# A change to a kernel

A Trainium2 kernel in raw Bass. Each change is traced through the code before it is run; then its result is given, and at the end why.

## The inputs

From the reference program:

~~~python
kernel_name = 'mk_prb_d1_jaxref_r4_e43d69'
_drawn_inputs = setup_inputs
def setup_inputs(seed: int=0):
    np.random.seed(seed)
    _w = jnp.asarray
    def _L0_attn_setup():
        import jax, jax.numpy as jnp
        import numpy as np
        import math
        D_MODEL = 256
        NUM_HEADS = 16
        D_HEAD = D_MODEL // NUM_HEADS
        N_FREQ = D_HEAD // 2 + 1
        COMPRESSION_RATIO = 0.5
        def _spectral_filter(t, mask):
            tf = jnp.fft.rfft(t, axis=-1)
            tf = tf * mask
            return jnp.fft.irfft(tf, n=t.shape[-1], axis=-1).astype(t.dtype)
        key = jax.random.key(seed)
        k_x, k_qkv, k_out, k_b, k_m = jax.random.split(key, 5)
        B, S = (2, 512)
        x = jax.random.normal(k_x, (B, S, D_MODEL), dtype=jnp.float32)
        w_qkv = jax.random.normal(k_qkv, (D_MODEL, 3 * D_MODEL), dtype=jnp.float32) / math.sqrt(D_MODEL)
        w_out = jax.random.normal(k_out, (D_MODEL, D_MODEL), dtype=jnp.float32) / math.sqrt(D_MODEL)
        b_out = jax.random.normal(k_b, (D_MODEL,), dtype=jnp.float32) * 0.01
        init_logit = math.log(COMPRESSION_RATIO / (1.0 - COMPRESSION_RATIO))
        mask_logits = init_logit + 0.1 * jax.random.normal(k_m, (N_FREQ,), dtype=jnp.float32)
        return {'x': x, 'w_qkv': w_qkv, 'w_out': w_out, 'b_out': b_out, 'mask_logits': mask_logits}
    _L0_attn_in = _L0_attn_setup()
    def _L0_ffn_setup():
        import jax, jax.numpy as jnp
        import numpy as np
        import math
        BETA = 0.9
        THRESHOLD = 1.0
        NUM_STEPS = 5
        ALPHA = 2.0
        @jax.custom_vjp
        def spike_fn(u):
            return (u > 0).astype(u.dtype)
        def _spike_fwd(u):
            return (spike_fn(u), u)
        def _spike_bwd(u, g):
            s = jnp.pi / 2.0 * ALPHA * u
            return (g * (ALPHA / 2.0) / (1.0 + s * s),)
        spike_fn.defvjp(_spike_fwd, _spike_bwd)
        key = jax.random.key(seed)
        k1, k2, k3 = jax.random.split(key, 3)
        n_embd = 256
        x = jax.random.normal(k1, (4, 512, n_embd), dtype=jnp.float32)
        W_fc = jax.random.normal(k2, (4 * n_embd, n_embd), dtype=jnp.float32) / math.sqrt(n_embd)
        W_proj = jax.random.normal(k3, (n_embd, 4 * n_embd), dtype=jnp.float32) / math.sqrt(4 * n_embd)
        return {'x': x, 'W_fc': W_fc, 'W_proj': W_proj}
    _L0_ffn_in = _L0_ffn_setup()
    _d = {'L0_attn_x': _L0_attn_in['x'], 'L0_attn_w_qkv': _L0_attn_in['w_qkv'], 'L0_attn_w_out': _L0_attn_in['w_out'], 'L0_attn_b_out': _L0_attn_in['b_out'], 'L0_attn_mask_logits': _L0_attn_in['mask_logits'], 'L0_ffn_W_fc': _L0_ffn_in['W_fc'], 'L0_ffn_W_proj': _L0_ffn_in['W_proj']}
    _x0 = _d['L0_attn_x']
    _d['L0_attn_x'] = jax.random.normal(jax.random.fold_in(jax.random.key(seed), 1), (2, 2048, 256), dtype=_x0.dtype)
    del _x0
    return _d
def setup_inputs(seed=0):
    import zlib
    import numpy as np
    out = dict(_drawn_inputs(seed))
    spreads = {}
    factors = {'L0_attn_b_out': 7.009, 'L0_attn_mask_logits': 35.705}
    for name, (base, spread) in spreads.items():
        noise = np.random.default_rng([zlib.crc32(name.encode()), seed]).standard_normal(out[name].shape)
        drawn = base * np.exp(spread * noise) if base else spread * noise
        out[name] = jnp.asarray(drawn.astype(out[name].dtype))
    for name, factor in factors.items():
        out[name] = (out[name] * factor).astype(out[name].dtype)
    return out
~~~

## The kernel

This version passes the check below. Parts that the changes do not touch are left out, as marked.

~~~python
from contextlib import ExitStack
import numpy as np
import concourse.bass as bass
from concourse import mybir
P = 128
B, S, D = 2, 2048, 256
H, DH = 16, 16
F = 4 * D
NF = DH // 2 + 1
TOK = B * S
KC = D // P
NT = TOK // P
TB = S // P
BLK = 512
NB = TOK // BLK
KT = BLK // P
QB = 2 * H * DH // P
FC = F // P
HALF = S // 2
ROWS = 4 * DH + 2
UNITS = 2 * TB
STEPS = 2 * TB
LEAD = 8
FIRST_MAX = 2 * (UNITS - LEAD)
ALONE = STEPS * (B * H - 1) + LEAD
LAG = 2
WARM = 10
FIRST = 6
PS = 4
QK_BANKS = 2
PIECE = 6 * 16
USES = 3
STACK = 6 * 16
SIDE = 4 * DH
SPIKES = 5
BETA = 0.9
EPS = 1e-5
SCALE = float(DH) ** -0.5
# ... lines 39 to 41 left out
ALU = mybir.AluOpType
ACT = mybir.ActivationFunctionType
AX = mybir.AxisListType.X
def build(nc, x, wqk, wv, wout, bout, logits, wfc, wproj, basis, eye, out):
    with ExitStack() as ctx:
        def sb(name, shape, dt=F32):
            return ctx.enter_context(nc.sbuf_tensor(name, shape, dt))
        def sem(name):
            return ctx.enter_context(nc.semaphore(name))
        qk_dram = nc.dram_tensor("qk_scratch", [2, H, 2, DH, TOK], F32, kind="Internal").ap()
        zero_dram = nc.dram_tensor("zero_scratch", [2, S], F32, kind="Internal").ap()
# ... lines 53 to 55 left out
        counts = sb("counts", [P, NT, D], BF16)
        qst = [sb(f"qst{i}", [ROWS, S], F32R) for i in range(2)]
        kst = [sb(f"kst{i}", [ROWS, S], F32R) for i in range(2)]
        qup = sb("qup", [P, S], F32R)
        kup = [sb(f"kup{i}", [P, HALF], F32R) for i in range(2)]
        probs = sb("probs", [P, PS, HALF])
        vst = [sb(f"vst{i}", [P, TB, 32]) for i in range(2)]
        wfc_sb = sb("wfc_sb", [P, KC, F])
# ... lines 64 to 73 left out
        o_turned = [sb(f"o_turned{i}", [P, D]) for i in range(2)]
        pmax = sb("pmax", [P, TB, 4])
        nmax = sb("nmax", [P, 8])
        shift = sb("shift", [P, 32])
# ... lines 78 to 87 left out
        hilo = [[t.rearrange("p (c t) -> p c t", c=2) for t in
                 (probs[:, 2, :], probs[:, 3, :], relu_sb[:, :, :].rearrange("p f t -> p (f t)"),
                  hid_sb[:, :, :].rearrange("p f t -> p (f t)"))],
                [attnT[:, 1, w * HALF:(w + 1) * HALF].rearrange("p (c t) -> p c t", c=2) for w in range(QB)]]
        early = counts[:, :, :].bitcast(F32).rearrange("p a b -> p (a b)")
        basis_sb = early[:, 0:NF * P].rearrange("p (f e) -> p f e", f=NF)
        at = NF * P
        wqk_raw = early[:, at:at + QB * D].rearrange("p (b d) -> p b d", b=QB)
        at += QB * D
        wqk_sb = early[:, at:at + KC * QB * P].rearrange("p (c e) -> p c e", c=KC)
        at += KC * QB * P
        wv_sb = early[:, at:at + KC * D].rearrange("p (c e) -> p c e", c=KC)
        at += KC * D
        filter_sb = early[:, at:at + P]
        assert at + 2 * P <= NT * D // 2
        filter_acc = [filter_sb, early[:, at + P:at + 2 * P]]
        ends = [xnT[:, t // 4, (t % 4) * KT * D:(t % 4 + 1) * KT * D].rearrange("p (k d) -> p k d", k=KT) for t in range(NB)]
        ring = ctx.enter_context(nc.psum_tensor("ring", [P, 3, HALF], F32))
        banks = ctx.enter_context(nc.psum_tensor("banks", [P, 2, BLK], F32))
        po, misc = banks[:, 0, :], banks[:, 1, :]
        even_slot, max_slot, odd_slot = (ring[:, k, :] for k in range(3))
        def first_part(n):
            if n < 2 * TB:
                return n % TB // 2, n // TB * 2 + n % 2
            return n // 4, n % 4
        def score_slot(g):
            if g >= ALONE:
                return ring[:, (2 * ALONE + g - ALONE) % 3, :]
            return ring[:, (4 * (g // 2) + g % 2) % 3, :]
        def unit_slot(g):
            return ring[:, (4 * (g // 2) + 2 + g % 2) % 3, :]
        mx = max_slot.rearrange("p (c e) -> p c e", c=2)
        proj_end = [ring[:, k, :].rearrange("p (k d) -> p k d", k=KT) for k in range(3)]
        ident_in = sem("ident_in")
        logits_in = sem("logits_in")
        const_in = sem("const_in")
        wfc_in = sem("wfc_in")
        wproj_in = sem("wproj_in")
        late_in = sem("late_in")
        preset = sem("preset")
        zero_out = sem("zero_out")
        filt_act = sem("filt_act")
        filt_dve = sem("filt_dve")
        fold_done = sem("fold_done")
        fold_taken = sem("fold_taken")
        x_landed = [sem(f"x_landed{i}") for i in range(2)]
        first_x = [sem(f"first_x{k}") for k in range(KT)]
        ln_step = sem("ln_step")
        var_ready = sem("var_ready")
        std_ready = sem("std_ready")
        ln_done = sem("ln_done")
        tr_done = sem("tr_done")
        xb_ready = sem("xb_ready")
        xnt_copied = sem("xnt_copied")
        qk_ready = sem("qk_ready")
        hi_ready = sem("hi_ready")
        lo_done = sem("lo_done")
        stored = [[sem(f"stored{i}_{k}") for k in range(2)] for i in range(QB)]
        v_ready = sem("v_ready")
        v_taken = sem("v_taken")
        first_in = [sem(f"first_in{i}") for i in range(2)]
        stack_in = [sem(f"stack_in{i}") for i in range(2)]
        blank_in = sem("blank_in")
        qup_in = [sem(f"qup_in{i}") for i in range(2)]
        kup_in = [sem(f"kup_in{i}") for i in range(2)]
        mx_ready = sem("mx_ready")
        mx_taken = sem("mx_taken")
        max_step = sem("max_step")
        shift_split = sem("shift_split")
        shift_blank = sem("shift_blank")
        shift_turned = sem("shift_turned")
        shift_in = sem("shift_in")
        score_ready = sem("score_ready")
        exp_done = sem("exp_done")
        pv_done = sem("pv_done")
        vst_ready = sem("vst_ready")
        po_taken = sem("po_taken")
        misc_full = sem("misc_full")
        misc_taken = sem("misc_taken")
        den_ready = sem("den_ready")
        normalised = sem("normalised")
        squared = sem("squared")
        lif_step = sem("lif_step")
        lif_done = sem("lif_done")
        o_blank = sem("o_blank")
        out_turned = sem("out_turned")
        out_moved = [[sem(f"out_moved{b}_{half}") for half in range(2)] for b in range(B)]
# ... lines 175 to 182 left out
        def use(i, k):
            return USES * i + 2 + k
        DOWN, UP_A, UP_B = range(USES)
        def qk_psum(w):
            return banks[:, w % QK_BANKS, :]
        block = ctx.enter_context(nc.Block())
        @block.sync
        def _(sp):
# ... lines 191 to 199 left out
            for r in range(2):
                for c in range(2):
                    sp.dma_start(zero_dram[r:r + 1, c * HALF:(c + 1) * HALF],
                                 probs[0:1, 3, :]).then_inc(zero_out, 16)
            def store_block(t):
                for w in range(QB):
                    g = w % 2
                    sp.wait_ge(lo_done, QB * t + w + 1 + QK_BANKS)
                    for part in range(2):
                        dst = qk_dram[w // 2, g * 8:(g + 1) * 8, part, :, t * BLK:(t + 1) * BLK]
                        sp.dma_start(dst, hilo[t % 2][w][:, part, :]).then_inc(stored[w][t % 2], 16)
            def load_stack(h, b):
                tok = slice(b * S, (b + 1) * S)
                for part in range(2):
                    for dup in range(2):
                        r = (2 * part + dup) * DH
                        sp.dma_start(qst[b][r:r + DH, :].bitcast(F32), qk_dram[0, h, part, :, tok]).then_inc(stack_in[b], 16)
                for dup in range(2):
                    r = dup * 2 * DH
                    src = qk_dram[1, h, :, :, tok].rearrange("r d t -> (r d) t")
                    sp.dma_start(kst[b][r:r + 2 * DH, :].bitcast(F32), src).then_inc(stack_in[b], 16)
            def load_upper_keys(h, b):
                for dup in range(2):
                    r = SIDE + dup * 2 * DH
                    src = qk_dram[1, h, :, :, b * S:(b + 1) * S].rearrange("r d (u c e) -> (r d) u c e", u=2, c=2)
                    sp.dma_start(kup[b][r:r + 2 * DH, :].rearrange("p (u e) -> p u e", u=2).bitcast(F32),
                                 src[:, :, 1, :]).then_inc(kup_in[b], 16)
            def load_upper_queries(h, b, half):
                cols = slice(half * HALF, (half + 1) * HALF)
                for part in range(2):
                    for dup in range(2):
                        r = SIDE + (2 * part + dup) * DH
                        src = qk_dram[0, h, part, :, b * S + half * HALF:b * S + (half + 1) * HALF]
                        sp.dma_start(qup[r:r + DH, cols].bitcast(F32), src).then_inc(qup_in[half], 16)
            def store_shift(n, b, half):
                sp.wait_ge(shift_turned, n + 1)
                cols = slice(half * HALF, (half + 1) * HALF)
                dst = qst[b][4 * DH:ROWS, cols].rearrange("r (t j q) -> r t j q", j=4, q=32)
                for j in range(4):
                    sp.dma_start(dst[:, :, j, :].bitcast(F32), shiftT[32 * j:32 * j + 16, :]).then_inc(shift_in, 16)
            def move_output(i, half):
                n, h, b = 2 * i + half, i // 2, i % 2
                sp.wait_ge(out_turned, n + 1)
                row, col = h * DH % P, b * S + half * HALF
                dst = attnT[row:row + DH, h * DH // P, col:col + HALF].rearrange("e (t j q) -> e t j q", j=4, q=32)
                for j in range(4):
                    src = o_turned[half][32 * j:32 * j + DH, :].rearrange("e (t q) -> e t q", q=32)
                    sp.dma_start(dst[:, :, j, :], src).then_inc(out_moved[b][half], 16)
            def load_first(piece):
                for w in range(QB):
                    for k in range(2):
                        sp.wait_ge(stored[w][k], 32 * (piece + 1))
                cols = slice(piece * HALF, (piece + 1) * HALF)
                for part in range(2):
                    for dup in range(2):
                        r = (2 * part + dup) * DH
                        sp.dma_start(qst[0][r:r + DH, cols].bitcast(F32), qk_dram[0, 0, part, :, cols]).then_inc(first_in[piece], 16)
                for dup in range(2):
                    r = dup * 2 * DH
                    sp.dma_start(kst[0][r:r + 2 * DH, cols].bitcast(F32),
                                 qk_dram[1, 0, :, :, cols].rearrange("r d t -> (r d) t")).then_inc(first_in[piece], 16)
            for t in range(NB):
                store_block(t)
                if t == 2:
                    sp.wait_ge(zero_out, 64)
                    sp.dma_start(qst[0][4 * DH:ROWS, :].bitcast(F32), zero_dram).then_inc(blank_in, 16)
                    load_first(0)
                if t == 4:
                    load_first(1)
                if t == 5:
                    sp.dma_start(wfc_sb[:], wfc.rearrange("(c p) e -> p c e", p=P)).then_inc(wfc_in, 16)
                    sp.dma_start(wproj_sb[:], wproj.rearrange("(c p) e -> p c e", p=P)).then_inc(wproj_in, 16)
                if t == NB - 2:
                    load_upper_keys(0, 0)
                    load_upper_queries(0, 0, 1)
                    store_shift(0, 0, 0)
            for w in range(QB):
                for k in range(2):
                    sp.wait_ge(stored[w][k], 32 * (NB // 2))
            def head(h, b, last=False):
                i = 2 * h + b
                if not last:
                    if i:
                        sp.wait_ge(exp_done, STEPS * i + 2)
                    load_stack(h + b, 1 - b)
                    load_upper_keys(h + b, 1 - b)
                    load_upper_queries(h + b, 1 - b, 0)
                if i:
                    move_output(i - 1, 1)
                store_shift(2 * i + 1, b, 1)
                if not last:
                    sp.wait_ge(mx_ready, FIRST_MAX + STEPS * i + LEAD)
                    load_upper_queries(h + b, 1 - b, 1)
                else:
                    sp.wait_ge(misc_full, use(i - 1, UP_B) + 1)
                    for t in range(NB):
                        sp.dma_start(ends[t], x_blocks[t]).then_inc(end_x[t], 16)
                move_output(i, 0)
                if not last:
                    store_shift(2 * i + 2, 1 - b, 0)
            head(0, 0)
            sp.dma_start(wout_sb[:], wout.rearrange("(c p) e -> p c e", p=P)).then_inc(late_in, 16)
            sp.dma_start(bout_sb[:], bout.partition_broadcast(P)).then_inc(late_in, 16)
            for i in range(1, 2 * (H - 1)):
                head(i // 2, i % 2)
            head(H - 1, 0)
            head(H - 1, 1, last=True)
            move_output(B * H - 1, 1)
            for t in range(NB):
                for part in ((slice(0, KT),) if t < NB - 1 else (slice(0, KT // 2), slice(KT // 2, KT))):
                    sp.wait_ge(end_sum, t + 1 + (part.start > 0))
                    sp.dma_start(out_blocks[t][:, part, :], ends[t][:, part, :]).then_inc(end_out, 16)
            sp.wait_ge(end_out, 16 * (NB + 1))
        @block.gpsimd
        def _(pool):
# ... lines 315 to 317 left out
            for i in range(2):
                pool.wait_ge(preset, 2 + 3 * i)
                pool.memset(kst[i][4 * DH:ROWS, :].bitcast(F32), 1.0).then_inc(preset, 1)
                pool.wait_ge(preset, 3 + 3 * i)
                pool.memset(vst[i][:, :, DH:DH + 1], 1.0).then_inc(preset, 1)
# ... lines 323 to 327 left out
            pool.sem_inc(mx_taken, 2)
            pool.sem_inc(exp_done, 2)
            pool.sem_inc(pv_done, PS)
            pool.sem_inc(squared, 2)
            for free in (v_taken, lif_done):
                pool.sem_inc(free, 1)
            with pool.Fori(0, NB // 2) as n:
                for p in range(2):
                    t = 2 * n + p
                    pool.wait_ge(xb_ready, t + 1)
                    pool.tensor_copy(xnT[:, :, bass.ds(t * BLK, BLK)], xb[:, p]).then_inc(xnt_copied, 1)
            def stage_v(h, b, after):
                pool.wait_ge(pv_done, after)
                pool.tensor_copy(vst[b][:, :, 0:DH],
                                 v_all[:, b * TB:(b + 1) * TB, bass.ds(h * DH, DH)]).then_inc(vst_ready, 1)
# ... lines 343 to 345 left out
            LIF_LINKS = 4 * (SPIKES - 1) + 2
            def square(tile, part, k):
                c = slice(part * FC // 2, (part + 1) * FC // 2)
                pool.wait_ge(misc_taken, use(tile - 1, k) + 1)
                pool.tensor_tensor(hid_sb[:, c], relu_sb[:, c], relu_sb[:, c], ALU.mult).then_inc(squared, 1)
            square(0, 0, UP_A)
            def head(h, b, last=False):
                i = 2 * h + b
                if not last:
                    stage_v(h + b, 1 - b, STEPS * i + PS)
                square(i, 1, UP_B)
                n = LIF_LINKS * i
                pool.wait_ge(misc_taken, use(i, DOWN) + 1)
                pool.tensor_tensor(acc, zeros, zeros, ALU.add)
                pool.tensor_scalar(spks[0], y_sb[:], 1.0, None, ALU.is_gt)
                pool.tensor_scalar(decayed, y_sb[:], BETA, None, ALU.mult).then_inc(lif_step, 1)
                for step in range(1, SPIKES):
                    pool.wait_ge(lif_step, n + 1)
                    pool.tensor_tensor(upd, decayed, y_sb[:], ALU.add).then_inc(lif_step, 1)
                    pool.wait_ge(lif_step, n + 2)
                    pool.tensor_tensor(mem, upd, spks[(step + 1) % 2], ALU.subtract).then_inc(lif_step, 1)
                    pool.wait_ge(lif_step, n + 3)
                    pool.tensor_tensor(acc, acc, spks[(step + 1) % 2], ALU.add).then_inc(lif_step, 1)
                    pool.tensor_scalar(spks[step % 2], mem, 1.0, None, ALU.is_gt)
                    pool.tensor_scalar(decayed, mem, BETA, None, ALU.mult).then_inc(lif_step, 1)
                    n += 4
                pool.wait_ge(lif_step, n + 1)
                pool.tensor_tensor(acc, acc, spks[(SPIKES - 1) % 2], ALU.add).then_inc(lif_step, 1)
                pool.wait_ge(lif_step, n + 2)
                pool.tensor_tensor(carrier[:, 1:2], zeros[:, 0:1], zeros[:, 0:1], ALU.add)
                pool.tensor_copy(counts[:, bass.ds(i, 1), :].rearrange("p a d -> p (a d)"), acc).then_inc(lif_done, 1)
                if not last:
                    square(i + 1, 0, UP_A)
            for h in range(H - 1):
# ... lines 380 to 384 left out
        def _(act):
            act.wait_ge(logits_in, 16)
            act.activation(filt[:, 1, :], filt[:, 0, :], ACT.Exp, scale=-1.0).then_inc(filt_act, 1)
            def deviation(t):
                act.wait_ge(var_ready, t + 1)
                act.activation(rstd[:, 1, :], rstd[:, 0, :], ACT.Sqrt).then_inc(std_ready, 1)
            def take_transposed(t, p):
                act.wait_ge(tr_done, t + 1 + 2)
                act.wait_ge(xnt_copied, t + 1)
                act.activation(xb[:, p], even_slot.rearrange("p (c e) -> p c e", c=KC),
                               ACT.Copy).then_inc(xb_ready, 1)
            def load_x(t):
                act.wait_ge(ln_done, t - 1)
                act.dma_start(x_in[:, t % 2], x_blocks[t]).then_inc(x_landed[t % 2], 16)
            def take_high(t, w):
                act.wait_ge(qk_ready, QB * t + w + 1)
                if t > 1:
                    act.wait_ge(stored[w][t % 2], 32 * (t // 2))
                act.activation(hilo[t % 2][w][:, 0, :].bitcast(F32R), qk_psum(w), ACT.Copy).then_inc(hi_ready, 1)
            def take_v(t):
                act.wait_ge(v_ready, t + 1)
                act.activation(v_all[:, bass.ds(t * KT, KT), :], odd_slot.rearrange("p (k d) -> p k d", k=KT),
                               ACT.Copy).then_inc(v_taken, 1)
# ... lines 408 to 415 left out
            for t in range(NB):
                for w in range(QB):
                    take_high(t, w)
                    if w == 0 and t < NB - 3:
                        load_x(t + 3)
                    if t == 4 and w == 1:
                        deviation(6)
                if t < NB - 1:
# ... lines 424 to 431 left out
            def exponentials(g, s):
                act.wait_ge(score_ready, g + 1)
                act.wait_ge(pv_done, g + 1)
                act.activation(probs[:, s % PS, :], score_slot(g), ACT.Exp, scale=SCALE).then_inc(exp_done, 1)
            def take_up(tile, part, k):
                act.wait_ge(misc_full, use(tile - 1, k) + 1)
                act.wait_ge(squared, 2 * tile + part + 1)
                act.activation(relu_sb[:, part * FC // 2:(part + 1) * FC // 2, :],
                               misc.rearrange("p (f t) -> p f t", f=FC // 2), ACT.Relu).then_inc(misc_taken, 1)
            def head(h, b, last=False):
                i = 2 * h + b
                for s in range(FIRST, STEPS + FIRST):
                    if s == 10:
                        take_up(i, 1, UP_B)
                    if s == 26:
                        act.wait_ge(misc_full, use(i, DOWN) + 1)
                        act.wait_ge(lif_done, i + 1)
                        act.activation(y_sb[:], misc[:, 0:D], ACT.Copy).then_inc(misc_taken, 1)
                    if s == 34 and not last:
                        take_up(i + 1, 0, UP_A)
                    if s < STEPS or not last:
                        exponentials(STEPS * i + s, s)
            act.wait_ge(xnt_copied, NB + 2)
            for s in range(FIRST):
                if s in (2, 3):
                    act.wait_ge(stored[s - 2][0], 32 * (NB // 2))
                if s == 4:
                    for w in (2, 3):
                        act.wait_ge(stored[w][0], 32 * (NB // 2))
                    take_up(0, 0, UP_A)
                exponentials(s, s)
# ... lines 463 to 468 left out
        def _(pe):
            def transpose_block(t, p):
                pe.wait_ge(ln_done, t + 1)
                for c in range(KC):
                    for k in range(KT):
                        mm = pe.transpose(even_slot[:, c * BLK + k * P:c * BLK + (k + 1) * P],
                                          x_norm[:, p, k, c * P:(c + 1) * P], ident[:])
                mm.then_inc(tr_done, 1)
            def fold_filter():
                pe.wait_ge(filt_dve, NF + 2)
                for w in range(QB):
                    for c in range(KC):
                        mm = pe.matmul(max_slot[:, c * BLK + w * P:c * BLK + (w + 1) * P],
                                       wqk_raw[:, w, c * P:(c + 1) * P], filter_acc[(NF - 1) % 2],
                                       start=True, stop=True)
                mm.then_inc(fold_done, 1)
            def first_max(n):
                (tile, chunk), c = first_part(n), n % 2
                pe.wait_ge(mx_taken, n + 1)
                if n == 0:
                    pe.wait_ge(preset, 8)
                    pe.wait_ge(blank_in, 16)
                if n in (0, TB):
                    pe.wait_ge(first_in[n // TB], PIECE)
                pe.matmul(mx[:, c, :], qst[0][:, tile * P:(tile + 1) * P], kst[0][:, chunk * BLK:(chunk + 1) * BLK],
                          start=True, stop=True).then_inc(mx_ready, 1)
            def project_qk(t, p, n=None):
                pe.wait_ge(xb_ready, t + 1)
                for w in range(QB):
                    pe.wait_ge(lo_done, QB * t + w + 1)
                    for c in range(KC):
                        mm = pe.matmul(qk_psum(w), wqk_sb[:, c, w * P:(w + 1) * P], xb[:, p, c, :],
                                       start=(c == 0), stop=(c == KC - 1))
                        if c == KC - 1:
                            mm.then_inc(qk_ready, 1)
                        if n is not None:
                            first_max(n + 2 * w + c)
            def project_v(t, p, n=None, tiles=range(KT)):
                pe.wait_ge(v_taken, t + 1)
                for k in tiles:
                    for c in range(KC):
                        mm = pe.matmul(odd_slot[:, k * D:(k + 1) * D], xb[:, p, c, k * P:(k + 1) * P], wv_sb[:, c, :],
                                       start=(c == 0), stop=(c == KC - 1))
                        if k == KT - 1 and c == KC - 1:
                            mm.then_inc(v_ready, 1)
                        if n is not None:
                            first_max(n + 2 * k + c)
            def next_transpose(t, p):
                pe.wait_ge(xb_ready, t)
                transpose_block(t, p)
            pe.wait_ge(preset, 2)
            for n in range(WARM):
                pe.matmul(max_slot[:, 0:D], lif[:, 4, 0:P], lif[:, 4, :], start=True, stop=True)
            pe.wait_ge(ident_in, 16)
            transpose_block(0, 0)
            pe.wait_ge(const_in, 48)
            pe.wait_ge(xb_ready, 1)
            project_v(0, 0, tiles=range(2))
            fold_filter()
            project_v(0, 0, tiles=range(2, KT))
            pe.wait_ge(fold_taken, 1)
            for t in range(NB):
                project_qk(t, t % 2, TB * (t - 5) if t > 4 else None)
                if t < NB - 1:
                    next_transpose(t + 1, (t + 1) % 2)
                if t:
                    project_v(t, t % 2, TB * (t - 5) + 8 if t > 4 else None)
            def maxima(g, unit, b):
                tile, part = unit // 2, unit % 2
                slot, toks = unit_slot(g), slice(tile * P, (tile + 1) * P)
                pe.matmul(slot[:, 0:BLK], qst[b][0:SIDE, toks], kst[b][0:SIDE, 2 * part * BLK:(2 * part + 1) * BLK],
                          start=True, stop=True)
                pe.matmul(slot[:, BLK:2 * BLK], qup[SIDE:2 * SIDE, toks], kup[b][SIDE:2 * SIDE, part * BLK:(part + 1) * BLK],
                          start=True, stop=True).then_inc(mx_ready, 1)
            def scores(g, s, b):
                half, kt = s // TB, s % TB
                for c in range(2):
                    q = half * HALF + c * BLK
                    mm = pe.matmul(score_slot(g)[:, c * BLK:(c + 1) * BLK], kst[b][:, kt * P:(kt + 1) * P],
                                   qst[b][:, q:q + BLK], start=True, stop=True)
                mm.then_inc(score_ready, 1)
            def times_v(g, s, b):
                half, kt = s // TB, s % TB
                quarters = probs[:, s % PS, :].rearrange("p (t j q) -> p j t q", j=4, q=32)
                pe.wait_ge(exp_done, g + 1 + 2)
                for j in range(4):
                    mm = pe.matmul(po[32 * j:32 * (j + 1), half * D:(half + 1) * D], vst[b][:, kt, :],
                                   quarters[:, j], start=(kt == 0), stop=(kt == TB - 1))
                mm.then_inc(pv_done, 1)
            def taken(g):
                return FIRST_MAX + 2 + g + 1
            def pair(h, b, s, last=False, beside=lambda: None):
                i = 2 * h + b
                g = STEPS * i + s
                ahead = s < LEAD or not last
                mb = b if s < LEAD else 1 - b
                sb_ = b if s < STEPS else 1 - b
                scored = s < STEPS or not last
                if s == LEAD and ahead:
                    pe.wait_ge(stack_in[mb], STACK * (h + 1))
                    pe.wait_ge(kup_in[mb], 32 * (h + 1 + b))
                    pe.wait_ge(qup_in[0], 64 * (i + 1))
                if s == LEAD + TB and ahead:
                    pe.wait_ge(qup_in[1], 64 * (i + 2))
                if scored:
                    if s % STEPS == 0:
                        pe.wait_ge(shift_in, 64 * (2 * i + (3 if s else 1)))
                    if s == TB:
                        pe.wait_ge(shift_in, 64 * (2 * i + 2))
                    for x in (g, g + 1):
                        if x == 1:
                            pe.wait_ge(mx_taken, FIRST_MAX + 2)
                        elif x >= ALONE + 3:
                            pe.wait_ge(exp_done, x)
                        elif x > ALONE or x % 2:
                            pe.wait_ge(mx_taken, taken(x - 3))
                        elif x:
                            pe.wait_ge(exp_done, x + 2)
                        scores(x, x % STEPS, sb_)
                beside()
                if ahead:
                    if g == 0:
                        pe.wait_ge(v_taken, NB + 1)
                        pe.wait_ge(kup_in[0], 32)
                        pe.wait_ge(qup_in[1], 64)
                    else:
                        pe.wait_ge(mx_taken, taken(g - 1))
                    maxima(g, (s - LEAD) % UNITS, mb)
                if ahead:
                    pe.wait_ge(exp_done, g + 3)
                    maxima(g + 1, (s + 1 - LEAD) % UNITS, mb)
                for v in (s - LAG, s - LAG + 1):
                    if v >= 0 and (v < STEPS or not last):
                        if v % TB == 0:
                            pe.wait_ge(po_taken, 2 * i + v // TB)
                            pe.wait_ge(vst_ready, i + 1 + v // STEPS)
                        times_v(STEPS * i + v, v % STEPS, b if v < STEPS else 1 - b)
            def up(tile, f):
                for c in range(KC):
                    mm = pe.matmul(misc[:, (f % 4) * P:(f % 4 + 1) * P], wfc_sb[:, c, f * P:(f + 1) * P],
                                   xnT[:, c, tile * P:(tile + 1) * P], start=(c == 0), stop=(c == KC - 1))
                return mm
            def down(f):
                return pe.matmul(misc[:, 0:D], hid_sb[:, f, :], wproj_sb[:, f, :],
                                 start=(f == 0), stop=(f == FC - 1))
            def head(h, b, last=False):
                i = 2 * h + b
                def beside(s):
                    if s == 6:
                        up(i, 6)
                    if s == 8:
                        up(i, 7).then_inc(misc_full, 1)
                    if s == 10:
                        pe.wait_ge(misc_taken, use(i, DOWN))
                        pe.wait_ge(squared, 2 * i + 3)
                        if i == 0:
                            pe.wait_ge(wproj_in, 16)
                        down(0)
                    if s in (12, 14, 16):
                        down((s - 10) // 2)
                    if s == 18:
                        pe.wait_ge(squared, 2 * i + 4)
                        down(4)
                    if s in (20, 22):
                        down((s - 10) // 2)
                    if s == 24:
                        down(7).then_inc(misc_full, 1)
                    if last:
                        return
                    if s == 26:
                        pe.wait_ge(misc_taken, use(i, UP_A))
                        up(i + 1, 0)
                    if s in (28, 30):
                        up(i + 1, (s - 26) // 2)
                    if s == 32:
                        up(i + 1, 3).then_inc(misc_full, 1)
                    if s == 34:
                        pe.wait_ge(misc_taken, use(i, UP_B))
                        up(i + 1, 4)
                    if s == 36:
                        up(i + 1, 5)
                for s in range(FIRST, STEPS + FIRST, 2):
                    pair(h, b, s, last, lambda: beside(s))
            pe.wait_ge(wfc_in, 16)
            pe.wait_ge(xnt_copied, NB + 2)
            def first_up(s):
                if s == 0:
                    pe.wait_ge(lo_done, QB * NB + QK_BANKS)
                    up(0, 0)
                    up(0, 1)
                if s == 2:
                    up(0, 2)
                    up(0, 3).then_inc(misc_full, 1)
                if s == 4:
                    pe.wait_ge(misc_taken, use(-1, UP_B))
                    up(0, 4)
                    up(0, 5)
# ... lines 666 to 673 left out
            for t in range(NB):
                pe.wait_ge(out_moved[t * BLK // S][t * BLK % S // HALF], 64 * H)
                if t >= 3:
                    pe.wait_ge(end_sum, t - 2)
                for k in range(KT):
                    tok = t * BLK + k * P
                    for c in range(KC):
                        mm = pe.matmul(proj_end[t % 3][:, k, :], attnT[:, c, tok:tok + P], wout_sb[:, c, :],
                                       start=(c == 0), stop=(c == KC - 1))
                    if t == NB - 1 and k == KT // 2 - 1:
                        mm.then_inc(end_proj, 1)
                mm.then_inc(end_proj, 1)
        @block.vector
        def _(dve):
            LN_LINKS = 7
# ... lines 689 to 704 left out
            def block_rstd(t):
                base = LN_LINKS * t
                dve.wait_ge(std_ready, t + 1)
                dve.reciprocal(rstd[:, 2, :], rstd[:, 1, :]).then_inc(ln_step, 1)
                dve.wait_ge(ln_step, base + 3)
                dve.tensor_tensor(rstd[:, 3, :], rstd[:, 2, :], rstd[:, 2, :], ALU.mult).then_inc(ln_step, 1)
                dve.wait_ge(ln_step, base + 4)
                dve.tensor_tensor(rstd[:, 4, :], rstd[:, 3, :], rstd[:, 0, :], ALU.mult).then_inc(ln_step, 1)
                dve.wait_ge(ln_step, base + 5)
                dve.tensor_scalar(rstd[:, 3, :], rstd[:, 4, :], -0.5, 1.5, ALU.mult, ALU.add).then_inc(ln_step, 1)
                dve.wait_ge(ln_step, base + 6)
                dve.tensor_tensor(rstd[:, 4, :], rstd[:, 3, :], rstd[:, 2, :], ALU.mult).then_inc(ln_step, 1)
            def block_scale(t):
                p = t % 2
                dve.wait_ge(ln_step, LN_LINKS * t + 7)
                dve.wait_ge(tr_done, t + 1)
                for k in range(KT):
                    last = dve.tensor_scalar(x_norm[:, p, k, :], x_in[:, p, k, :], meanvar[:, k, 0:1],
                                             rstd[:, 4, k:k + 1], ALU.subtract, ALU.mult)
                last.then_inc(ln_done, 1)
            def normalise(t):
                block_stats(t)
                block_rstd(t)
                block_scale(t)
            def build_filter():
                dve.wait_ge(filt_act, 1)
                dve.tensor_scalar(filt[:, 2, :], filt[:, 1, :], 1.0, None, ALU.add).then_inc(filt_dve, 1)
                dve.wait_ge(filt_dve, 1)
                dve.reciprocal(filt[:, 0, :], filt[:, 2, :]).then_inc(filt_dve, 1)
                dve.wait_ge(filt_dve, 2)
                dve.wait_ge(const_in, 48)
                for f in range(NF):
                    to, gate = filter_acc[f % 2], filt[:, 0, f:f + 1]
                    if f == 0:
                        dve.tensor_scalar(to, basis_sb[:, f, :], gate, None, ALU.mult).then_inc(filt_dve, 1)
                    else:
                        dve.wait_ge(filt_dve, f + 2)
                        dve.scalar_tensor_tensor(out=to, in0=basis_sb[:, f, :], scalar=gate, in1=filter_acc[1 - f % 2],
                                                 op0=ALU.mult, op1=ALU.add).then_inc(filt_dve, 1)
            def first_max(n):
                tile, chunk = first_part(n)
                dve.wait_ge(mx_ready, n + 1)
                dve.tensor_reduce(pmax[:, tile, chunk:chunk + 1], mx[:, n % 2, :], AX, ALU.max).then_inc(mx_taken, 1)
            def unit_max(g, s):
                unit = (s - LEAD) % UNITS
                tile, first = unit // 2, 2 * (unit % 2)
                dve.wait_ge(mx_ready, FIRST_MAX + g + 1)
                dve.tensor_reduce(pmax[:, tile, first:first + 2],
                                  unit_slot(g).rearrange("p (c e) -> p c e", c=2), AX, ALU.max).then_inc(mx_taken, 1)
            def low_part(t, w):
                dve.wait_ge(hi_ready, QB * t + w + 1)
                dve.tensor_tensor(hilo[t % 2][w][:, 1, :].bitcast(F32R), qk_psum(w), hilo[t % 2][w][:, 0, :],
                                  ALU.subtract).then_inc(lo_done, 1)
            def split_shift(link, n, half, chunks=None):
                if link == 0:
                    dve.wait_ge(mx_taken, chunks + 2)
                    dve.tensor_reduce(nmax[:], pmax[:, half * 8:half * 8 + 8, :], AX, ALU.max,
                                      negate=True).then_inc(max_step, 1)
                if link == 1:
                    dve.wait_ge(max_step, 2 * n + 1)
                    dve.tensor_copy(shift[:, 0:8].bitcast(F32R), nmax[:]).then_inc(max_step, 1)
                if link == 2:
                    dve.wait_ge(max_step, 2 * n + 2)
                    dve.tensor_tensor(shift[:, 8:16].bitcast(F32R), nmax[:], shift[:, 0:8],
                                      ALU.subtract).then_inc(shift_split, 1)
                if link == 3:
                    dve.wait_ge(shift_split, n + 1)
                    if n:
                        dve.wait_ge(shift_in, 64 * n)
                    else:
                        dve.wait_ge(shift_blank, 1)
                    dve.transpose(shiftT[:], shift[:]).then_inc(shift_turned, 1)
# ... lines 777 to 781 left out
            for t in range(NB):
                if t == NB - 1:
                    for link in range(4):
                        split_shift(link, 0, 0, 2 * TB)
                for w in range(QB):
                    if t > 4:
                        for n in range(2):
                            first_max(TB * (t - 5) + 2 * w + n)
                    low_part(t, w)
                    if t == 4 and w < 3:
                        (block_stats, block_rstd, block_scale)[w](6)
                if t < 4:
# ... lines 794 to 799 left out
            def take_output(h, b, half):
                n = 2 * (2 * h + b) + half
                dve.wait_ge(pv_done, (n + 1) * TB + PS)
                dve.transpose(o_sb[:, half, :, :].rearrange("p t e -> p (t e)"),
                              po[:, half * D:(half + 1) * D]).then_inc(po_taken, 1)
# ... lines 805 to 819 left out
            def end_bias_of(t):
                dve.wait_ge(end_x[t], 16)
                dve.tensor_tensor(ends[t], ends[t], bout_sb[:, :].rearrange("p (k d) -> p k d", k=1).broadcast_to([P, KT, D]),
                                  ALU.add).then_inc(end_bias, 1)
            def end_base_of(t):
                dve.wait_ge(end_bias, t + 1)
                dve.wait_ge(lif_done, min(4 * t + 5, NT + 1))
                dve.scalar_tensor_tensor(out=ends[t], in0=counts[:, t * KT:(t + 1) * KT, :], scalar=1.0 / SPIKES,
                                         in1=ends[t], op0=ALU.mult, op1=ALU.add).then_inc(end_base, 1)
            for s in range(FIRST):
                unit_max(s, s)
            def head(h, b, last=False):
                i = 2 * h + b
                for s in range(FIRST, STEPS + FIRST):
                    g = STEPS * i + s
                    if s == TB + LAG:
                        take_output(h, b, 0)
                    if s == STEPS + LAG:
                        take_output(h, b, 1)
                    for half, start in ((1, LEAD), (0, LEAD + TB)):
                        if s == start and (half or not last):
                            for link in range(4):
                                split_shift(link, 2 * i + 2 - half, half, FIRST_MAX + g)
                    if s < LEAD or not last:
                        unit_max(g, s)
                    if s == TB + LAG + 1:
                        normalise_output(h, b, 0)
                    if last and s == TB + LAG + 1:
                        dve.wait_ge(late_in, 32)
                        for t in range(NB):
                            end_bias_of(t)
                        for t in range(2):
                            end_base_of(t)
                    if s == STEPS + LAG + 1:
                        normalise_output(h, b, 1)
            for h in range(H - 1):
# ... lines 856 to 859 left out
            for t in range(NB):
                if t + 2 < NB:
                    end_base_of(t + 2)
                dve.wait_ge(end_base, t + 1)
                for part in ((slice(0, KT),) if t < NB - 1 else (slice(0, KT // 2), slice(KT // 2, KT))):
                    dve.wait_ge(end_proj, t + 1 + (part.start > 0))
                    dve.tensor_tensor(ends[t][:, part, :], proj_end[t % 3][:, part, :], ends[t][:, part, :],
                                      ALU.add).then_inc(end_sum, 1)
def filter_basis():
    e = np.arange(DH)
    one = np.zeros((NF, DH, DH))
    for f in range(NF):
        weight = 1.0 if f in (0, DH // 2) else 2.0
        one[f] = weight / DH * np.cos(2 * np.pi * f * (e[:, None] - e[None, :]) / DH)
    full = np.zeros((P, NF, P), np.float32)
    for g in range(P // DH):
        full[g * DH:(g + 1) * DH, :, g * DH:(g + 1) * DH] = one.transpose(1, 0, 2)
    return full
def kernel(L0_attn_x, L0_attn_w_qkv, L0_attn_w_out, L0_attn_b_out, L0_attn_mask_logits, L0_ffn_W_fc, L0_ffn_W_proj):
# ... lines 879 to 896 left out
    args = {
        name: nc.dram_tensor(name, a.shape, mybir.dt.from_np(a.dtype), kind="ExternalInput").ap()
        for name, a in arrays.items()
    }
    out = nc.dram_tensor("out", (B, S, D), F32, kind="ExternalOutput").ap()
# ... lines 902 to 905 left out
~~~

## The check

Each version is built for the chip and then run in the instruction-level simulator with its race detector on. The run must end, and the outputs must be finite and agree with the reference within bounds. A version can fail by a data race, a semaphore race, a deadlock, NaN or inf, wrong values, a read of memory that it has not written, or a refusal by the build. The simulator fills memory that was never written with NaN and refuses most reads of bytes that still belong to an earlier tile.

## Change 1, to the kernel above

~~~diff
--- before.py
+++ after.py
@@ -109,11 +109,14 @@
         def first_part(n):
             if n < 2 * TB:
                 return n % TB // 2, n // TB * 2 + n % 2
-            return n // 4, n % 4
+            return TB // 2 + (n - 2 * TB) // 2, n % 2
         def score_slot(g):
             if g >= ALONE:
                 return ring[:, (2 * ALONE + g - ALONE) % 3, :]
             return ring[:, (4 * (g // 2) + g % 2) % 3, :]
+        def unit_of(s):
+            turn, at = divmod((s - LEAD) % UNITS, TB)
+            return turn * TB // 2 + at % (TB // 2), at // (TB // 2)
         def unit_slot(g):
             return ring[:, (4 * (g // 2) + 2 + g % 2) % 3, :]
         mx = max_slot.rearrange("p (c e) -> p c e", c=2)
@@ -147,6 +150,7 @@
         v_taken = sem("v_taken")
         first_in = [sem(f"first_in{i}") for i in range(2)]
         stack_in = [sem(f"stack_in{i}") for i in range(2)]
+        second_in = [sem(f"second_in{i}") for i in range(2)]
         blank_in = sem("blank_in")
         qup_in = [sem(f"qup_in{i}") for i in range(2)]
         kup_in = [sem(f"kup_in{i}") for i in range(2)]
@@ -273,14 +277,31 @@
                     load_upper_keys(0, 0)
                     load_upper_queries(0, 0, 1)
                     store_shift(0, 0, 0)
-            for w in range(QB):
-                for k in range(2):
-                    sp.wait_ge(stored[w][k], 32 * (NB // 2))
+            def load_second(piece):
+                for w in range(QB):
+                    for k in range(2):
+                        sp.wait_ge(stored[w][k], 32 * (3 + piece))
+                cols = slice(piece * HALF, (piece + 1) * HALF)
+                tok = slice(S + piece * HALF, S + (piece + 1) * HALF)
+                keys = qk_dram[1, 0, :, :, tok].rearrange("r d t -> (r d) t")
+                for part in range(2):
+                    for dup in range(2):
+                        r = (2 * part + dup) * DH
+                        sp.dma_start(qst[1][r:r + DH, cols].bitcast(F32), qk_dram[0, 0, part, :, tok]).then_inc(second_in[piece], 16)
+                        if piece == 0:
+                            sp.dma_start(qup[SIDE + r:SIDE + r + DH, cols].bitcast(F32),
+                                         qk_dram[0, 0, part, :, tok]).then_inc(second_in[piece], 16)
+                for dup in range(2):
+                    r = dup * 2 * DH
+                    sp.dma_start(kst[1][r:r + 2 * DH, cols].bitcast(F32), keys).then_inc(second_in[piece], 16)
+                    sp.dma_start(kup[1][SIDE + r:SIDE + r + 2 * DH, piece * BLK:(piece + 1) * BLK].bitcast(F32),
+                                 keys[:, BLK:2 * BLK]).then_inc(second_in[piece], 16)
+            load_second(0)
+            load_second(1)
             def head(h, b, last=False):
                 i = 2 * h + b
-                if not last:
-                    if i:
-                        sp.wait_ge(exp_done, STEPS * i + 2)
+                if i and not last:
+                    sp.wait_ge(exp_done, STEPS * i + 2)
                     load_stack(h + b, 1 - b)
                     load_upper_keys(h + b, 1 - b)
                     load_upper_queries(h + b, 1 - b, 0)
@@ -533,8 +554,8 @@
                     next_transpose(t + 1, (t + 1) % 2)
                 if t:
                     project_v(t, t % 2, TB * (t - 5) + 8 if t > 4 else None)
-            def maxima(g, unit, b):
-                tile, part = unit // 2, unit % 2
+            def maxima(g, s, b):
+                tile, part = unit_of(s)
                 slot, toks = unit_slot(g), slice(tile * P, (tile + 1) * P)
                 pe.matmul(slot[:, 0:BLK], qst[b][0:SIDE, toks], kst[b][0:SIDE, 2 * part * BLK:(2 * part + 1) * BLK],
                           start=True, stop=True)
@@ -564,10 +585,14 @@
                 mb = b if s < LEAD else 1 - b
                 sb_ = b if s < STEPS else 1 - b
                 scored = s < STEPS or not last
-                if s == LEAD and ahead:
-                    pe.wait_ge(stack_in[mb], STACK * (h + 1))
-                    pe.wait_ge(kup_in[mb], 32 * (h + 1 + b))
-                    pe.wait_ge(qup_in[0], 64 * (i + 1))
+                if i == 0 and s == LEAD:
+                    pe.wait_ge(second_in[0], 12 * 16)
+                if i == 0 and s == LEAD + TB // 2:
+                    pe.wait_ge(second_in[1], 8 * 16)
+                if s == LEAD and ahead and i:
+                    pe.wait_ge(stack_in[mb], STACK * (h + b))
+                    pe.wait_ge(kup_in[mb], 32 * (h + 1))
+                    pe.wait_ge(qup_in[0], 64 * i)
                 if s == LEAD + TB and ahead:
                     pe.wait_ge(qup_in[1], 64 * (i + 2))
                 if scored:
@@ -593,10 +618,10 @@
                         pe.wait_ge(qup_in[1], 64)
                     else:
                         pe.wait_ge(mx_taken, taken(g - 1))
-                    maxima(g, (s - LEAD) % UNITS, mb)
+                    maxima(g, s, mb)
                 if ahead:
                     pe.wait_ge(exp_done, g + 3)
-                    maxima(g + 1, (s + 1 - LEAD) % UNITS, mb)
+                    maxima(g + 1, s + 1, mb)
                 for v in (s - LAG, s - LAG + 1):
                     if v >= 0 and (v < STEPS or not last):
                         if v % TB == 0:
@@ -746,10 +771,9 @@
                 dve.wait_ge(mx_ready, n + 1)
                 dve.tensor_reduce(pmax[:, tile, chunk:chunk + 1], mx[:, n % 2, :], AX, ALU.max).then_inc(mx_taken, 1)
             def unit_max(g, s):
-                unit = (s - LEAD) % UNITS
-                tile, first = unit // 2, 2 * (unit % 2)
+                tile, part = unit_of(s)
                 dve.wait_ge(mx_ready, FIRST_MAX + g + 1)
-                dve.tensor_reduce(pmax[:, tile, first:first + 2],
+                dve.tensor_reduce(pmax[:, tile, 2 * part:2 * part + 2],
                                   unit_slot(g).rearrange("p (c e) -> p c e", c=2), AX, ALU.max).then_inc(mx_taken, 1)
             def low_part(t, w):
                 dve.wait_ge(hi_ready, QB * t + w + 1)
~~~

### Trace

1. Hunks in order.
   - `first_part`: the tail n = 32..47 is remapped. New `unit_of(s)` gives (tile, part).
   - New semaphores `second_in[0..1]`.
   - SP: the wait on all of `stored` is replaced by `load_second(0)` and `load_second(1)`, which write `qst[1]`, `kst[1]`, `qup` columns 0:1024 and `kup[1]`. `head` now runs its three loads only when `i and not last`.
   - PE `maxima`: takes s instead of a unit number.
   - PE `pair`: `second_in` waits for i == 0; new thresholds on `stack_in`, `kup_in` and `qup_in[0]` for later i.
   - PE calls of `maxima` pass s and s + 1.
   - DVE `unit_max`: tile and `pmax` columns come from `unit_of`.

2. Coverage of the first head. Constants: TB = 16, UNITS = STEPS = 32, LEAD = 8, FIRST_MAX = 48. For n = 0..31 the tiles are 0..7 with chunks 0..3, as before. For n = 32 the result is tile 8, chunk 0; n = 33 gives (8, 1); n = 47 gives (15, 1). So tiles 8..15 have chunks 0 and 1. For s = 0..7, `(s - LEAD) % UNITS` = 24..31, so turn = 1, at = 8..15, tile = 8..15, part = 1, which is chunks 2 and 3. All 16 by 4 entries of `pmax` are written once. The PE and DVE share `first_part` and `unit_of`, so the two sides agree.

3. Are the halves complete when `split_shift` reads them? Half 1 at s = 8 waits for `mx_taken` at 48 + 8 + 2, which is all of units s = 0..7. Units for s = 8..23 have turn 0 and tiles 0..7, parts 0 then 1; half 0 is reduced at s = 24 after them. Units s = 24..39 have turn 1 and tiles 8..15; half 1 is reduced at the next head's s = 8. The loops place each `split_shift` before the `unit_max` of the same s. Closed.

4. Operands of the first units. Units g = 0..7 read `qup[SIDE:2 * SIDE, toks]` with tiles 8..15, columns 1024..2047, and `kup[0]` part 1. `load_upper_queries(0, 0, 1)` and `load_upper_keys(0, 0)` write these, and PE waits `kup_in[0]` at 32 and `qup_in[1]` at 64 for g == 0. Closed. `load_second(0)` writes only columns 0:1024 of `qup`, which these units do not read.

5. `load_second` sources. Piece 0 reads tokens 2048..3071, blocks 4 and 5. It waits `stored[w][k]` at 32 * 3 = 96. Could the stores of blocks 6 and 7, on the same semaphores, fill that count early? The Trainium skill's DMA page warns that two DMAs in flight on one semaphore can meet a threshold before the earlier one landed. Here `take_high` for t = 6 waits `act.wait_ge(stored[w][t % 2], 32 * (t // 2))` = 96 before writing the staging buffer, and the store of block 6 follows `lo_done`. Block 6's increments therefore begin after 96. The same holds for block 7 on parity 1. Piece 1 waits 128, the full count. Closed.

6. The removed wait on all of `stored` also kept later SP writes to `attnT` off the `hilo[1]` staging. `load_second(1)` waits for the same 32 * 4 on every w and k before `head(0, 0)` begins, so that protection remains.

7. `load_second` counts and destinations. Piece 0 issues 4 `qst`, 4 `qup`, 2 `kst` and 2 `kup` DMAs: 12 * 16, the PE's threshold. Piece 1 issues 4 + 2 + 2 = 8, also the threshold. `kup[1]` columns piece * 512 receive `keys[:, BLK:2 * BLK]`, tokens 512..1023 of the piece, which is the `c = 1` selection of `load_upper_keys`. Every destination has partitions in dim 0.

8. Order of use in i = 0. At s = 8..15 the unit is part 0, tiles 0..7: piece 0 suffices. At s = 16 part 1 begins, and `if i == 0 and s == LEAD + TB // 2` waits for piece 1. At s = 24 `qup` half 1 is needed: `qup_in[1]` at 128 is met by the initial load and the one in `head(0, 0)`. That load follows `mx_ready` at 48 + 8, so units 0..7 have finished reading half 1. Closed.

9. Counters for i ≥ 1. Which loads still increment each one? In SP head (h, b), the loads go to batch 1 - b, and head (0, 0) no longer makes them.
   - `stack_in[1]` at b = 0 has h loads; `stack_in[0]` at b = 1 has h + 1. The threshold `STACK * (h + b)` matches both.
   - `qup_in[0]`: i loads after head i, threshold 64 * i. Matches.
   - `kup_in[1]` at b = 0: h loads of 32, since `load_second` increments `second_in` instead. `kup_in[0]` at b = 1: one early `load_upper_keys(0, 0)` plus h + 1, so h + 2. The threshold is `32 * (h + 1)` for both. It disagrees with both.

10. Follow i = 1 (h = 0, b = 1, mb = 0). SP waits `exp_done` at 34, then issues the load of `qst[0]` and `kst[0]`, then `load_upper_keys(1, 0)` into `kup[0]`, then `qup`. PE at s = 8, g = 40, runs `pe.wait_ge(kup_in[mb], 32 * (h + 1))` = 32. That value was already there from the early load and was waited for at g == 0. The new load brings it to 64. `maxima(40, 8, 0)` then reads `kup[0][SIDE:2 * SIDE, 0:BLK]`.

11. Does another wait order that DMA before the matmul? `stack_in[0]` at 96 belongs to DMAs issued earlier; `qup_in[0]` at 64 to ones issued later on the same queue. The Trainium skill's DMA page says completion is not FIFO per issuing engine and that placing two DMAs on one queue does not order them; only the DMA's own full count shows its data landed. The `kup` DMAs increment only `kup_in[0]`, and nothing waits for 64 there before g = 40. The write and read of `kup[0]` are unordered. If the old bytes were read, the maxima would use head 0's keys.

12. Follow i = 2 (h = 1, b = 0, mb = 1). SP head (1, 0) makes the first counted load into `kup[1]`, giving `kup_in[1]` = 32. PE at s = 8 waits for 64. The next increment is in SP head (2, 0), which waits `exp_done` at 32 * 4 + 2, and that needs PE's later scores. PE and SP would stop for ever. This fault is certain too, but lies one head later than step 10.

13. Weighing. The remapping and early loads close. The `kup_in` thresholds fail twice: one load short at i = 1, an unordered write and read of `kup[0]`, and one load too many at i = 2, a deadlock. The race is met first in execution, and lacks ordering on every schedule. The forecast is a data race on `kup[0]`; the deadlock would be the report only if that overlap were not caught.

Verdict before the run: it fails with a data race (chance of passing: 2 in 100).

### Result

The version deadlocked.

~~~text
DeadlockException: Deadlock detected!
simulate(): machine quiescent with 29 timeline(s) still parked — deadlock:
  core 0 I-1609: parked on SemWait { wait: SyncWait { sync_type: semaphore, id: 162, ant_name: Some("misc_taken"), wait_mode: sem_ge_imm, wait_value: Some(8), wait_reg: None }, receive_overhead_ns: 35 }
  core 0 I-20097: parked on SemWait { wait: SyncWait { sync_type: semaphore, id: 149, ant_name: Some("mx_ready"), wait_mode: sem_ge_imm, wait_value: Some(121), wait_reg: None }, receive_overhead_ns: 7 }
[cut]
~~~

## Trying a fix

Step 12 found it. DVE's `unit_max(72, 8)` waits for `mx_ready` 121, and likely Pool's `square(2, 1, UP_B)` for `misc_taken` 8; PE's own line is probably cut. `kup_in[1]` needs `32 * h`; for step 10's missing wait, `kup_in[0]` needs `32 * (h + 2)`.

~~~diff
--- before.py
+++ after.py
@@ -592,5 +592,5 @@
                 if s == LEAD and ahead and i:
                     pe.wait_ge(stack_in[mb], STACK * (h + b))
-                    pe.wait_ge(kup_in[mb], 32 * (h + 1))
+                    pe.wait_ge(kup_in[mb], 32 * (h + 2 * b))
                     pe.wait_ge(qup_in[0], 64 * i)
                 if s == LEAD + TB and ahead:
~~~

`32 * (h + 2 * b)` asks `kup_in[1]` for the h loads issued by then and `kup_in[0]` for the early load plus h + 1, so the deadlock and the missing wait on the new load of `kup[0]` both close. Each later load into the same buffer is held by `exp_done` behind this wait. The `stack_in` and `qup_in` counts already match. The main risk is a left-out line that relies on the old order of loads; it looks small. Chance of passing: 90 in 100.

The patched version passed the check.

The run confirms that the deadlock is gone and that the check reports no race in the patched version, which was not run on a chip. The patch cures the fault: both thresholds now equal the loads issued by then, and the early loads and the new unit order stay. One line mends both batches, so no run tested the `kup_in[0]` part alone. No other place to mend shows.

## Why change 1 failed

The deciding rule comes from the code: a wait above every count that can be reached never ends. The later increments of `kup_in[1]` lie behind `exp_done`, which needs PE itself, so nothing could raise the count.

Before the change `32 * (h + 1 + b)` was right, because `head(0, 0)` loaded `kup[1]` on `kup_in[1]` too. A chip would hang as well; that is not run.

The trace in hindsight. Step 13 went wrong: "The race is met first in execution, and lacks ordering on every schedule". Steps 9 and 12 had the deadlock with the right numbers. Step 13 assumed that the checker would report the `kup[0]` overlap, although step 11 rested only on rules about when one DMA's count shows that another's data landed. The printed code showed that one fault stops every schedule, while the other needs the checker to flag an overlap.

The failing run got past i = 1 and its printed message names no race. Why is not shown. The wait on the new load was missing all the same: with h = 0 change 1's threshold of 32 was met by the early load.

Whether that could give stale bytes on a chip is less sure than step 11 says with "only the DMA's own full count shows its data landed". The Trainium skill's DMA page also says that an engine's semaphore increment lands only after every earlier write from that SDMA engine. By its rule for the engine count, the `kup[0]` loads (32 partitions) and the later `qup` loads (16 partitions) both run on 16 engines, so the full `qup_in[0]` count may order the earlier `kup[0]` writes. Step 11 left that out. No run shows harm from the missing wait. The patched version does not miss it: at h = 0, b = 1 it waits for 64.

The other recounted thresholds, `stack_in`, `second_in` and `qup_in`, hold.

To carry over. When a change moves a load to another semaphore, recount each buffer's remaining increments separately. If one wrong threshold leaves one buffer short and the other unreachable, and another wait may still order the short buffer's load, rank the unreachable wait as certain, since it stops every schedule.
